# A change to a kernel

A Trainium2 kernel in raw Bass. Each change is traced through the code before it is run; then its result is given, and at the end why.

## The inputs

From the reference program:

~~~python
kernel_name = 'mk_gnn_preln_d4_gnn_r8_78c9fd'
~~~

The reference program's inputs, by name, type and shape:

~~~text
x: float32 [6250, 64]
src: int32 [206250]
dst: int32 [206250]
edge_type_16: int32 [206250]
edge_type_32: int32 [206250]
edge_weight: float32 [206250]
L1_gnn_beta: float32 [2]
L2_gnn_weight: float32 [16, 64, 64]
L3_gnn_basis: float32 [30, 64, 64]
L3_gnn_coeff: float32 [32, 30]
L3_gnn_self_weight: float32 [64, 64]
L3_gnn_bias: float32 [64]
~~~

## The kernel

This version passes the check below. Parts that the changes do not touch are left out, as marked.

~~~python
import concourse.bass as bass
from concourse import mybir
from contextlib import ExitStack
F32 = mybir.dt.float32
BF16 = mybir.dt.bfloat16
I32 = mybir.dt.int32
ALU = mybir.AluOpType
ACT = mybir.ActivationFunctionType
AX = mybir.AxisListType.X
P = 128
ITEMS = 6
RING = 6
LONG = 12
THREE = 3
CREDIT = 16
D = 64
ROW = D + 1
FIELDS = 6
BIG = float(2 ** 100)
# ... lines 20 to 25 stand in the diff
class Plan:
    def __init__(self, nodes, edges, rel_a, rel_b, bases):
        self.nodes, self.edges = nodes, edges
        self.rel_a, self.rel_b, self.bases = rel_a, rel_b, bases
        self.blocks = -(-nodes // P)
        self.last = nodes - (self.blocks - 1) * P
        self.lanes, self.cols = P, -(-edges // P)
        self.full, self.left = edges // self.cols, edges % self.cols
# ... lines 34 to 43 left out
        self.groups = -(-most // ITEMS)
        self.items = self.groups * ITEMS
        assert self.last < P, "a row behind the last node serves the padding"
        self.loops = (self.groups - RING) // RING - 1
        self.loops -= 2 + self.loops % 2
        first = RING * (self.loops + 1)
        for r in range(self.loops):
            assert self.whole_by(r) <= RING * (r + 1)
        self.rest, at = {}, 0
        for r in range(self.loops, self.blocks - 2):
            at = max(self.whole_by(r) - first, at)
# ... lines 55 to 57 left out
        assert at <= self.groups - first
        self.ends_last = range(self.blocks - 2, self.blocks)
    def whole_by(self, r):
        return self.groups if r >= self.blocks - 2 else -(-(-(-(r + 1) * self.items // (self.blocks - 1))) // ITEMS)
# ... lines 62 to 64 left out
class At:
    def __init__(self, g):
        self.g = g
        self.turn, self.part = g // LONG, g % LONG // RING
        self.rnd, self.slot = g // RING, g % RING
        self.two, self.three = g % 2, g % 3
class Piece:
    def __init__(self, rnd, slot):
        self.g, self.slot, self.two = rnd * TURNS + slot, slot, slot % 2
def gnn_program(nc, x, src, dst, type_a, type_b, weight, beta, w_a, basis, coeff, w_self, bias, out):
    pl = Plan(x.shape[0], src.shape[0], w_a.shape[0], coeff.shape[0], basis.shape[0])
    NB, LANES, COLS, NI, NG = pl.blocks, pl.lanes, pl.cols, pl.items, pl.groups
    CH = pl.stage
    FULL = NB - 1
    def scratch(name, shape, dt=F32):
        return nc.dram_tensor(name, shape, dt).ap()
    bins_dst = scratch("bins_dst", (P * NI, FIELDS), I32)
    tables = [scratch(f"table{k}", (NB * P, D if k == 0 else ROW)) for k in range(3)]
    table_a = scratch("table_a", (NB * P * pl.rel_a, D))
    table_b = scratch("table_b", (NB * P * pl.rel_b, D))
    rel_w = scratch("rel_w", (pl.rel_b, D, D))
# ... lines 86 to 91 stand in the diff
            return ctx.enter_context(nc.sbuf_tensor(name, shape, dt))
        def sem(name):
            return ctx.enter_context(nc.semaphore(name))
        WCOLS = (pl.rel_a + pl.rel_b + 1) * D
        ZW = max(8 * COLS, 2 * NB * D + NB * ROW + (RING + 2) * ITEMS * ROW,
                 2 * NB * D + WCOLS)
        Z = sb("Z", [P, ZW])
        PAIR = ITEMS * ROW
        SPAN = (NB + ITEMS - 1) * ROW
        pay_d = sb("pay_d", [P, max(COLS * (FIELDS + 1), 2 * SPAN + CHUNK, NB * ROW + 8 * 512)], I32)
        PC = pl.piece
        weights = sb("weights", [P, max(3 * WCOLS // 2, COLS)])
        pd = sb("pd", [P, max(NI * FIELDS, 2 * D * D)], I32)
        def zcol(k, dt=F32):
            return Z[0:LANES, k * COLS:(k + 1) * COLS].bitcast(dt) if dt != F32 else Z[0:LANES, k * COLS:(k + 1) * COLS]
        src_c, dst_c, typ_c = zcol(0, I32), zcol(1, I32), zcol(2, I32)
        wgt_c, pos_c, tmp_c, earlier = zcol(3), zcol(5), zcol(6), zcol(7)[0:NB, :]
        bin_c, hot_c = zcol(4, BF16)[:, 0:COLS], zcol(4, BF16)[:, COLS:2 * COLS]
        tmp_i, lane_i = zcol(6, I32), zcol(5, I32)
# ... lines 111 to 113 left out
        typ_b = weights[0:LANES, 0:COLS].bitcast(I32)
# ... lines 115 to 119 left out
        assert o + 2 * PC * NB <= NI * FIELDS
        exp_3 = Z[:, COLS:COLS + 3 * COLS // 2].bitcast(BF16).rearrange("p (k c) -> p k c", k=3)
        low_c, high_c = hot_c, bin_c
        item_tmp = Z[:, 6 * COLS:6 * COLS + NI]
        slot_d = sb("slot_d", [P, 2, CH, FIELDS + 1], I32)
        PADS = max(c for c in range(1, 300) if NI % c == 0)
        pads = sb("pads", [P, PADS * FIELDS], I32)
        padi = pads[:, :].rearrange("p (n f) -> p n f", f=FIELDS)
        padf = pads[:, :].bitcast(F32).rearrange("p (n f) -> p n f", f=FIELDS)
        pdi = pd[:, 0:NI * FIELDS].rearrange("p (n f) -> p n f", f=FIELDS)
        pdf = pd[:, 0:NI * FIELDS].bitcast(F32).rearrange("p (n f) -> p n f", f=FIELDS)
# ... lines 131 to 142 left out
        rows = Z[:, o:o + RING * ITEMS * ROW].rearrange("p (s j f) -> p s j f", s=RING, j=ITEMS)
# ... lines 144 to 173 left out
        before = sb("before", [P, P])
# ... lines 175 to 194 left out
        cand = sb("cand", [P, P])
        node_max = sb("node_max", [P, P])
# ... lines 197 to 266 left out
        p_pair = ps[:, 3:6, 0:ITEMS * ROW]
# ... lines 268 to 282 left out
        RUNS = [min(THREE, CH - c) for c in range(0, CH, THREE)]
        RUN_COLS, LAST_RUN = [sum(RUNS[k::2]) for k in range(2)], (len(RUNS) - 1) % 2
# ... lines 285 to 295 left out
        table_made, table_stored = sem("table_made"), sem("table_stored")
# ... lines 297 to 300 left out
        blk_steps = [sem(f"blk_step{k}") for k in range(1, 16)]
        blk_root = sem("blk_root")
        blk_turned, ht_kept = sem("blk_turned"), sem("ht_kept")
        self_made, part_made, part_kept = sem("self_made"), sem("part_made"), sem("part_kept")
        half_stored = [sem(f"half_stored{h}") for h in range(4)]
        half_gathered = [sem(f"half_gathered{s}") for s in range(RING)]
# ... lines 307 to 312 stand in the diff
        dst_rows, multiplied, dotted, scored, scored_b = sem("dst_rows"), sem("multiplied"), sem("dotted"), sem("scored"), sem("scored_b")
        spread, group_max, max_made, top_made, risen = sem("spread"), sem("group_max"), sem("max_made"), sem("top_made"), sem("risen")
        keep_made, edge_max, shift_made, exp_made = sem("keep_made"), sem("edge_max"), sem("shift_made"), sem("exp_made")
        msg_made, summed = sem("msg_made"), sem("summed")
        tile_cleared, mass_made = sem("tile_cleared"), sem("mass_made")
        lift_made, low_made = sem("lift_made"), sem("low_made")
        added = sem("added")
        def done(n):
            return n + 1 + CREDIT
        EDGE, AGNN, PLAIN = "edge", "agnn", "plain"
        class Pass:
            def __init__(self, kind, every, gather, column=0, table=None):
                self.p = every
                self.kind, self.column, self.table = kind, column, table
                self.every = every * NG
                self.gather = gather * NG
                self.nth = gather
                self.softmax, self.scaled = kind == AGNN, kind != PLAIN
                self.local = pdf[:, :, 1]
            def gathers(self, at):
                return self.nth * -(-(NG - at.slot) // RING) + at.rnd
        p_edge = Pass(EDGE, 0, 0, 0, tables[0])
        p_agnn = [Pass(AGNN, 1, 1, 0, tables[1]), Pass(AGNN, 2, 2, 0, tables[2])]
        p_plain = [Pass(PLAIN, 3, 3, 4, table_a), Pass(PLAIN, 4, 4, 5, table_b)]
        def packed(at, j):
            two = at.known[j // 2]
            return (two - (two >> 12) * 4096, two >> 12)[j % 2]
        def first_place(at):
            return packed(at, 0).with_bounds(min_val=0, max_val=(NB - 1) * ROW)
        def offset_of(at, j):
            return packed(at, j).with_bounds(min_val=0, max_val=j * ROW) if j else 0
        def read_places(eng, at, words):
            at.known = nc.values_load_multi_w_load_instructions(
                packs[0:1, bass.ds(at.g * (ITEMS // 2), words)], engines=[eng.engine], min_val=0, max_val=2 ** 24 - 1,
                skip_runtime_bounds_check_because="places of blocks, packed")[1]
        def run_pass(eng, steps, count=NG, blocks=None):
            low, high = min(o for o, _ in steps), max(o for o, _ in steps)
            first = -low + RING
            assert first + RING * pl.loops + high <= count
            def turn(i):
                for off, step in steps:
                    if 0 <= i + off < count:
                        step(At(i + off))
            for i in range(-high, first):
                turn(i)
            for t in range(pl.loops):
                for k in range(RING):
                    turn(first + t * RING + k)
                    for step in blocks.get(k, ()):
                        step(Rank(t, t * RING + (RING - 1)))
            for j, i in enumerate(range(first + RING * pl.loops, count - low)):
                turn(i)
                for r, k in pl.rest.get(j, ()):
                    for step in blocks.get(k, ()):
                        step(Rank(r, pl.whole_by(r) - 1, r - pl.loops + 1))
            for r in pl.ends_last:
                for k in range(RING):
                    for step in blocks.get(k, ()):
                        step(Rank(r, NG - 1, r - pl.loops + 1))
        def run_pieces(eng, step):
            with eng.Fori(0, COLS // PC // TURNS) as t:
                for k in range(TURNS):
                    step(Piece(t, k))
# ... lines 376 to 378 left out
        WIDTH = {2: 256, 3: 512}
        PARTS = {2: pl.rel_a * D // WIDTH[2], 3: pl.rel_b * D // WIDTH[3]}
        HALVES = {2: pl.rel_a * D // 512, 3: pl.rel_b * D // 512}
# ... lines 382 to 396 left out
        def table_stores(k):
            return 16 * (1 + k * NB)
# ... lines 399 to 407 left out
        def _(sp):
# ... lines 409 to 422 left out
            sp.dma_start(bins_dst.rearrange("(p k n) f -> p k (n f)", p=P, n=PADS),
                         pads[:, :].unsqueeze(1).to_broadcast([P, NI // PADS, PADS * FIELDS])).then_inc(pads_stored, 16)
            sp.dma_start(basis_sb, basis.rearrange("b i o -> b (i o)")).then_inc(loaded_basis, 16)
            sp.dma_start(coeff_t[:, :], coeff.rearrange("r b -> b r"), allow_slow_non_contiguous=True).then_inc(loaded_basis, 16)
            sp.dma_start(bias_sb[:, :], bias.unsqueeze(0).to_broadcast([P, D])).then_inc(loaded_small, 16)
            sp.dma_start(beta_sb[:, :], beta.unsqueeze(0).to_broadcast([P, 2])).then_inc(loaded_small, 16)
            def stage(n, s):
                sp.dma_start(slot_d[0:LANES, s, :, :], payd[:, bass.ds((n * 2 + s) * CH, CH), :]).then_inc(staged[s], 16)
            for part, end in enumerate(pl.ends):
                sp.wait_ge(pay_ready, part + 1)
                first = pl.ends[part - 1] if part else 1
# ... lines 434 to 436 left out
                with sp.Fori(0, end - first) as t:
                    for s in range(2):
                        sp.wait_ge(scattered[s][LAST_RUN], (t + first) * (16 * RUN_COLS[LAST_RUN]))
                        stage(t + first, s)
# ... lines 441 to 446 left out
            sp.dma_start(pd[:, 0:NI * FIELDS], bins_dst.rearrange("(p n) f -> p (n f)", p=P)).then_inc(bins_loaded_d, 16)
            sp.wait_ge(local_kept, LOCAL_TURNS)
            sp.dma_start(locals_[0:FULL_TURNS * P * P].rearrange("(c n l) -> n c l", n=P, l=P), local_t[:, 0:FULL_TURNS, :]).then_inc(local_stored, 16)
            if NI % P:
                sp.dma_start(locals_[FULL_TURNS * P * P:NI * P].rearrange("(n l) -> n l", l=P),
                             local_t[0:NI % P, FULL_TURNS, :]).then_inc(local_stored, 16)
            sp.wait_ge(local_stored, LOCAL_STORES)
            def node_of(r):
                return nc.values_load_multi_w_load_instructions(
                    node_of_rank[0:1, r:r + 1], engines=[sp.engine], min_val=0, max_val=(NB - 1) * P,
                    skip_runtime_bounds_check_because="nodes of blocks")[1][0]
            sp.wait_ge(table_made, 1)
            for r in range(FULL):
                known = node_of(r).with_bounds(min_val=0, max_val=(NB - 2) * P)
                sp.dma_start(x_sb[:, r, :], x[bass.ds(known, P), :]).then_inc(x_reloaded, 16)
            sp.dma_start(x_sb[0:pl.last, FULL, :], x[FULL * P:, :]).then_inc(x_reloaded, 16)
# ... lines 463 to 468 stand in the diff
                    sp.dma_start(local_row[:, s, :], locals_[s * CHUNK:(s + 1) * CHUNK].unsqueeze(0).to_broadcast([P, CHUNK])).then_inc(local_loaded[s], 16)
            def store_rows(p, r):
                rank = Rank(r, 0, max(r - pl.loops + 1, 0))
# ... lines 472 to 505 stand in the diff
                if r < FULL:
# ... lines 507 to 512 stand in the diff
            nc.gpsimd.iota(iota[:, :], pattern=[[1, WIDE]], base=0, channel_multiplier=0,
                           allow_small_or_imprecise_dtypes=True).then_inc(iota_made, 1)
            nc.gpsimd.iota(lane[:, :], pattern=[[0, 1]], base=0, channel_multiplier=1,
                           allow_small_or_imprecise_dtypes=True).then_inc(iota_made, 1)
            g = nc.gpsimd
            g.memset(padi[:, :, 0], pl.nodes)
# ... lines 519 to 523 left out
            def scatter(n, s):
                pool.wait_ge(staged[s], (n + 1) * 16)
                for c in range(CH):
                    run, last = c // THREE, c % THREE == THREE - 1 or c == CH - 1
                    if last and run:
                        pool.wait_ge(scattered[s][(run - 1) % 2], (n * RUN_COLS[(run - 1) % 2] + sum(RUNS[(run - 1) % 2:run:2])) * 16)
                    elif last and n + s:
                        pool.wait_ge(scattered[1 - s][LAST_RUN], (n + s) * RUN_COLS[LAST_RUN] * 16)
                    nc.gpsimd.indirect_dma_start(
                        bins_dst, bass.IndirectOffsetOnAxis(ap=slot_d[0:LANES, s, c, FIELDS:FIELDS + 1], axis=0),
# ... lines 534 to 541 left out
            def gather(ps_):
                used = msg_made if ps_.scaled else summed
                width = ROW if ps_.softmax else D
                for g in range(NG):
                    at, ago = At(g), At(g - 1) if g else None
                    pool.wait_ge(used, done(g + (ps_.gather if ps_.scaled else ps_.every) - RING))
                    for j in range(ITEMS):
                        if j == THREE - 1 and ago:
# ... lines 550 to 555 stand in the diff
                                (half_gathered if j < THREE else gathered)[at.slot], 16)
            pool.wait_ge(bins_loaded_d, 16)
            for k, ps_ in enumerate([p_edge] + p_agnn):
                pool.wait_ge(table_stored, table_stores(k))
                gather(ps_)
            for k, ps_ in enumerate(p_plain):
                for h in range(HALVES[k + 2]):
                    pool.wait_ge(half_stored[h], 16 * NB * (k + 1 if h < HALVES[2] else 1) + 1)
                gather(ps_)
        @block.scalar
        def _(act):
            for s in (hot_t_made, hot_32_made, pen_made, fallen, keep_made, exp_made, mass_made):
                act.sem_inc(s, CREDIT + NG)
# ... lines 569 to 582 left out
            def work(ps_):
                e = ps_.every
                def penalty(at):
                    act.wait_ge(local_loaded[at.part], 16 * ((ps_.p - 1) * LOADS[at.part] + at.turn + 1))
                    nc.scalar.activation(pen_t[:, at.slot, :], local_row[:, at.part, at.slot * ITEMS * P:(at.slot + 1) * ITEMS * P],
                                         ACT.Abs, bias=less_lane[:, 0:1], scale=BIG).then_inc(pen_made, 1)
                def narrow_hots(at):
                    act.wait_ge(pen_made, done(e + at.g))
                    nc.scalar.activation(hot_t[:, at.slot, :, :].rearrange("p j e -> p (j e)"), pen_t[:, at.slot, :], ACT.Relu,
                                         bias=ones[:, 0:1], scale=-1.0 / BIG).then_inc(hot_t_made, 1)
                def wide_hots(at):
                    act.wait_ge(dst_rows, done(e + at.g - 2))
                    nc.scalar.activation(hot_32[:, at.two, :, :].rearrange("p j e -> p (j e)"), pen_t[:, at.slot, :], ACT.Relu,
                                         bias=ones[:, 0:1], scale=-1.0 / BIG).then_inc(hot_32_made, 1)
                def exponentials(at):
                    act.wait_ge(shift_made, done(e + at.g))
                    nc.scalar.activation(p_exp[:, at.two, :], shifted[:, at.two, :], ACT.Exp).then_inc(exp_made, 1)
                    nc.scalar.activation(msg[:, at.two, :, D], shifted[:, at.two, :], ACT.Exp).then_inc(mass_made, 1)
                def falls(at):
                    act.wait_ge(risen, done(e + at.g))
                    nc.scalar.activation(fall[:, at.two, :], rise[:, at.three, :], ACT.Relu, scale=-1.0).then_inc(fallen, 1)
                def factors(at):
                    act.wait_ge(fallen, done(e + at.g))
                    nc.scalar.activation(keep[:, at.slot, :], fall[:, at.two, :], ACT.Exp, scale=-1.0).then_inc(keep_made, 1)
                def tile_clear(at):
                    if at.g > 1:
                        act.wait_ge(added, done(e + at.g - 2))
                        nc.scalar.copy(p_items[at.two].rearrange("p (j f) -> p j f", j=ITEMS),
                                       zeros[:, 0:ROW].unsqueeze(1).to_broadcast([P, ITEMS, ROW])).then_inc(tile_cleared, 1)
# ... lines 612 to 646 left out
                def part_copied(c):
                    def one(at):
                        act.wait_ge(part_made, part_of(p, at, c + 1))
                        half = c * WIDTH[p] // 512
                        if spare_of(at) == 0 and c * WIDTH[p] % 512 == 0:
                            act.wait_ge(half_stored[half], (at.n + (p == 3 and half < HALVES[2]) * NB) * 16 + 1)
# ... lines 653 to 692 left out
            act.dma_start(tables[0].rearrange("(b p) f -> p b f", p=P), tab_0).then_inc(table_stored, 16)
# ... lines 694 to 698 left out
        def _(dve):
            for s in (factor_kept, hot_f_made, msg_made, added):
                dve.sem_inc(s, CREDIT)
            for s in (multiplied, dotted, scored, group_max, max_made, top_made, risen, shift_made, scored_b, lift_made, low_made):
                dve.sem_inc(s, CREDIT + NG)
# ... lines 704 to 750 left out
            def hot_col(turn, b, cut):
                dve.wait_ge(hot_col_used, turn - TURNED + CREDIT + 1)
                v.tensor_scalar(hot_cols[turn % TURNED][:, cut], bin_c[:, cut], float(b), None, ALU.is_equal).then_inc(hot_col_made, 1)
# ... lines 754 to 776 left out
            is_wide = nc.values_load_multi_w_load_instructions(
                wide[0:1, 0:1], engines=[dve.engine], min_val=0, max_val=1,
                skip_runtime_bounds_check_because="the result of a comparison")[1][0]
            with dve.If(is_wide == 1):
                dve.wait_ge(hot_col_used, WIDE_AT + CREDIT)
                dve.wait_ge(loaded_src, EACH)
                for k, (keys, less) in enumerate(((src_c, out_w), (dst_c, in_w))):
# ... lines 784 to 787 left out
                    with dve.Fori(0, NB) as b:
                        turn = k * NB + b
                        with dve.Fori(0, P) as n:
# ... lines 791 to 797 left out
                            v.reduce_max(cand[:, bass.ds(n, 1)], tmp_c, AX).then_inc(reduced, 1)
                            dve.wait_ge(reduced, i + 1)
                        v.engine_nop().then_inc(cand_made, 1)
                        dve.wait_ge(cand_turned, turn + 1)
                        v.reduce_max(block_max[:, :], p_max[:, 0:P], AX).then_inc(block_max_made, 1)
                        dve.wait_ge(block_max_made, turn + 1)
                        dve.wait_ge(node_max_spread, turn + 1)
                        v.tensor_copy(node_max[:, :], p_max[:, 0:P]).then_inc(node_max_kept, 1)
                        dve.wait_ge(node_max_kept, turn + 1)
# ... lines 807 to 837 left out
            for part, (start, end) in enumerate(zip([0] + pl.ends, pl.ends)):
# ... lines 839 to 849 left out
                def take_ranks(b):
                    turn = part * NB + b
                    dve.wait_ge(hot_col_used, NB + turn + CREDIT + 1)
                    if turn:
                        dve.wait_ge(ranks_taken, turn)
                    v.tensor_tensor(pos_c[:, cut], pos_c[:, cut], p_rank[:, turn % 2, 0:n], ALU.max).then_inc(ranks_taken, 1)
# ... lines 856 to 908 left out
            def piece(at):
# ... lines 910 to 916 left out
                v.tensor_tensor(parted[:, at.slot, 0:PC * 3 * NB].rearrange("p (c k b) -> p c k b", c=PC, k=3),
# ... lines 918 to 940 left out
            def work(ps_):
                e = ps_.every
                link(v.tensor_copy(numbers_2 if ps_.softmax else numbers_7, iota[:, 0:P]))
                def items(a, at):
                    return a[:, bass.ds(at.g * ITEMS, ITEMS)]
                def one_hots(at):
                    nodes = items(ps_.local, at).unsqueeze(2).to_broadcast([P, ITEMS, P])
                    every = (numbers_2 if ps_.softmax else numbers_7).unsqueeze(1).to_broadcast([P, ITEMS, P])
                    if ps_.softmax:
                        dve.wait_ge(summed, done(e + at.g - 3))
                        v.tensor_tensor(hot_f[:, at.three, :, :], every, nodes, ALU.is_equal).then_inc(hot_f_made, 1)
                    else:
                        dve.wait_ge(summed, done(e + at.g - 3))
                        v.tensor_tensor(hot_d[:, at.three, :, :], every, nodes, ALU.is_equal).then_inc(hot_f_made, 1)
                    if ps_.kind == EDGE:
                        v.tensor_copy(p_factor[:, at.three, :], items(pdf[:, :, 3], at)).then_inc(factor_kept, 1)
                def multiply(at):
                    dve.wait_ge(half_gathered[at.slot], (ps_.gathers(at) + 1) * (16 * THREE))
                    dve.wait_ge(gathered[at.slot], (ps_.gathers(at) + 1) * (16 * THREE))
                    if at.g < 3:
                        dve.wait_ge(dst_rows, done(e + at.g))
                    v.tensor_tensor(prod[:, at.two, :, :], rows[:, at.slot, :, 0:D], p_row[:, at.two, :, :],
                                    ALU.mult).then_inc(multiplied, 1)
                def dot_products(at):
                    dve.wait_ge(multiplied, done(e + at.g))
                    v.reduce_sum(dot[:, at.two, :], prod[:, at.two, :, :], AX).then_inc(dotted, 1)
                def scores(at):
                    dve.wait_ge(dotted, done(e + at.g))
                    v.tensor_tensor(score[:, at.three, :], dot[:, at.two, :], rows[:, at.slot, :, D], ALU.mult).then_inc(scored, 1)
                def lifts(at):
                    dve.wait_ge(scored, done(e + at.g))
                    v.tensor_scalar(lifted[:, at.two, :], score[:, at.three, :], lift[:, ps_.nth - 1:ps_.nth], None,
                                    ALU.add).then_inc(lift_made, 1)
                def hot_scores(at):
                    dve.wait_ge(lift_made, done(e + at.g))
                    v.tensor_tensor(hot_score[:, at.two, :, :], hot_f[:, at.three, :, :],
                                    lifted[:, at.two, :].unsqueeze(2).to_broadcast([P, ITEMS, P]), ALU.mult).then_inc(scored_b, 1)
                def group_maxima(at):
                    dve.wait_ge(spread, done(e + at.g))
                    v.reduce_max(gmax[:, at.two, :].rearrange("p (a j) -> p a j", a=2),
                                 p_v[:, :, 0:HALF * P].rearrange("p a (j e) -> p a j e", j=HALF), AX).then_inc(group_max, 1)
                def lowers(at):
                    dve.wait_ge(group_max, done(e + at.g))
                    v.tensor_scalar(lowered[:, at.two, :], gmax[:, at.two, :], lift[:, ps_.nth - 1:ps_.nth], None,
                                    ALU.subtract).then_inc(low_made, 1)
                def run_at(at, k):
                    k = (at.slot * ITEMS + k) % (RING * ITEMS)
                    return run[:, k:k + 1]
                def new_maxima(at):
                    o = at.slot * ITEMS
                    dve.wait_ge(low_made, done(e + at.g))
                    v.tensor_tensor_scan(run[:, o:o + ITEMS], items(fresh_b[:, 0, :], at), lowered[:, at.two, :], run_at(at, -1),
                                         ALU.add, ALU.max).then_inc(max_made, 1)
                def tops(at):
                    o = at.slot * ITEMS
                    back = slice(o + ITEMS - 2, o - 1 if o else None, -1)
                    dve.wait_ge(max_made, done(e + at.g))
                    v.tensor_tensor_scan(run[:, back], items(fresh_b[:, 1, :], at)[:, 0:ITEMS - 1], run[:, back], run_at(at, ITEMS - 1),
                                         ALU.add, ALU.max).then_inc(top_made, 1)
                def rises(at):
                    dve.wait_ge(top_made, done(e + at.g))
                    v.tensor_tensor(rise[:, at.three, :], run_at(at, -1), run_at(at, 0), ALU.subtract).then_inc(risen, 1)
                def less_maxima(at):
                    dve.wait_ge(edge_max, done(e + at.g))
                    v.tensor_tensor(shifted[:, at.two, :], score[:, at.three, :], p_tops[1 - at.two], ALU.subtract).then_inc(shift_made, 1)
                def messages(at):
                    if ps_.softmax:
                        dve.wait_ge(exp_made, done(e + at.g))
                        to, factor = msg[:, at.two, :, :], p_exp[:, at.two, :]
                    else:
                        to, factor = msg_d[:, at.three, :, :], p_factor[:, at.three, :]
                        dve.wait_ge(half_gathered[at.slot], (ps_.gathers(at) + 1) * (16 * THREE))
                        dve.wait_ge(gathered[at.slot], (ps_.gathers(at) + 1) * (16 * THREE))
                        v.tensor_copy(to[:, :, D], items(pdf[:, :, 2], at))
                        dve.wait_ge(factor_kept, done(at.g))
                    v.tensor_tensor(to[:, :, 0:D], rows[:, at.slot, :, 0:D],
                                    factor.unsqueeze(2).to_broadcast([P, ITEMS, D]), ALU.mult).then_inc(msg_made, 1)
                def sums_added(at):
                    dve.wait_ge(added, done(e + at.g - 1))
                    read_places(dve, at, 1)
                    dve.wait_ge(summed, done(e + at.g))
                    of_blocks = acc[:, bass.ds(first_place(at), PAIR)]
                    v.scalar_tensor_tensor(out=of_blocks, in0=of_blocks, scalar=keep[:, at.slot, :],
# ... lines 1024 to 1026 left out
                def x_of(rank):
                    return x_flat[:, bass.ds(rank.n * D, D)]
                def whole(rank):
                    rank.place = rank.n * ROW
                    dve.wait_ge(added, done(e + rank.last))
                    return acc[:, bass.ds(rank.place, D)], acc[:, bass.ds(rank.place + D, 1)]
                def cleared(rank, k):
                    of_block = acc[:, bass.ds(rank.place, ROW)]
# ... lines 1035 to 1042 left out
                def row_free(rank):
                    dve.wait_ge(table_stored, (rank.n * 16 if not rank.spare else 0) + table_stores(p))
                def with_factor(rank, k, column):
                    if ps_.softmax:
# ... lines 1047 to 1051 left out
                    then(rank, k + 1, v.tensor_scalar(tabs[:, rank.spare, D:ROW], blk_c[:, 3:4], beta_sb[:, column:column + 1], None, ALU.mult))
                def unit_row(rank, k):
                    to = unit[:, bass.ds(rank.place, D)]
# ... lines 1055 to 1134 left out
                def direct_sums(at):
                    dve.wait_ge(added, done(e + at.g - 1))
                    read_places(dve, at, 1)
                    dve.wait_ge(summed, done(e + at.g))
# ... lines 1139 to 1143 left out
                elif ps_.kind == EDGE:
                    dve.wait_ge(table_made, 1)
                    dve.wait_ge(table_stored, 16)
# ... lines 1147 to 1187 left out
            for h in range(HALVES[2]):
                dve.wait_ge(half_stored[h], 16 * NB + 1)
            v.memset(rows[:, :, :, D], 1.0).then_inc(ones_set, 1)
# ... lines 1191 to 1193 left out
        def _(pe):
            pe.sem_inc(summed, CREDIT)
            for s in (dst_rows, spread, edge_max):
                pe.sem_inc(s, CREDIT + NG)
# ... lines 1198 to 1218 left out
            is_wide = nc.values_load_multi_w_load_instructions(
                wide[0:1, 0:1], engines=[pe.engine], min_val=0, max_val=1,
                skip_runtime_bounds_check_because="the result of a comparison")[1][0]
            counts(GUARD_AT + 1, WIDE_AT)
            with pe.If(is_wide == 1):
                with pe.Fori(0, 2 * NB) as b:
                    pe.wait_ge(cand_made, b + 1)
                    mm(p_max[:, 0:P], cand[:, :], ident[:, :], start=True, stop=True).then_inc(cand_turned, 1)
# ... lines 1227 to 1235 left out
            for part, (start, end) in enumerate(zip([0] + pl.ends, pl.ends)):
                pe.wait_ge(from_made, part + 1)
                begin, n = start * 2 * CH, (end - start) * 2 * CH
                for b in range(NB):
                    turn = part * NB + b
                    hot = hot_cols[(NB + turn) % TURNED]
                    pe.wait_ge(hot_col_made, NB + turn + 1)
                    if turn > 1:
                        pe.wait_ge(ranks_taken, turn - 1)
# ... lines 1245 to 1276 left out
            def work(ps_):
                e = ps_.every
                def rows_of_destinations(at):
                    read_places(pe, at, ITEMS // 2)
                    pe.wait_ge(hot_32_made, done(e + at.g))
                    if at.g > 2:
                        pe.wait_ge(shift_made, done(e + at.g - 3))
                    for j in range(ITEMS):
                        place = (first_place(at) + offset_of(at, j)).with_bounds(min_val=0, max_val=(NB - 1) * ROW)
                        of_block = unit[:, bass.ds(place, D)]
                        last = mm(p_row[:, at.two, j, :], hot_32[:, at.two, j, :], of_block, start=True, stop=True)
                    last.then_inc(dst_rows, 1)
                def spread_scores(at):
                    pe.wait_ge(scored_b, done(e + at.g))
# ... lines 1291 to 1294 left out
                def maxima_of_edges(at):
                    pe.wait_ge(top_made, done(e + at.g))
                    for j in range(ITEMS):
                        k = at.slot * ITEMS + j
                        last = mm(p_tops[1 - at.two][:, j:j + 1], hot_t[:, at.slot, j, :], run[:, k:k + 1], start=True, stop=True)
# ... lines 1300 to 1302 left out
                def sums_per_item(at):
                    to = p_items[at.two]
                    read_places(pe, at, ITEMS // 2)
                    if at.g < 2:
                        pe.wait_ge(added, done(e + at.g - 2))
                        opened(to)
                        pe.wait_ge(mass_made, done(e + at.g))
                    else:
                        pe.wait_ge(tile_cleared, (p - 1) * (NG - 2) + at.g - 1)
                    pe.wait_ge(msg_made, done(ps_.gather + at.g))
                    for j in range(ITEMS):
                        last = mm(to[:, bass.ds(offset_of(at, j), ROW)], hot_f[:, at.three, j, :], msg[:, at.two, j, :],
                                  start=False, stop=at.g > 1 or j == ITEMS - 1, skip_group_check=at.g > 1)
                    last.then_inc(summed, 1)
                def sums_per_node(at):
                    if not ps_.scaled:
                        pe.wait_ge(hot_f_made, done(e + at.g))
                    read_places(pe, at, ITEMS // 2)
                    pe.wait_ge(added, done(e + at.g - 3))
                    opened(p_pair[:, at.three, :])
                    if ps_.scaled:
                        pe.wait_ge(msg_made, done(ps_.gather + at.g))
                    else:
                        pe.wait_ge(half_gathered[at.slot], (ps_.gathers(at) + 1) * (16 * THREE))
                        pe.wait_ge(gathered[at.slot], (ps_.gathers(at) + 1) * (16 * THREE))
                    for j in range(ITEMS):
                        given = msg_d[:, at.three, j, :] if ps_.scaled else rows[:, at.slot, j, :]
                        last = mm(p_pair[:, at.three, bass.ds(offset_of(at, j), ROW)], hot_d[:, at.three, j, :], given,
                                  start=False, stop=j == ITEMS - 1)
                    last.then_inc(summed, 1)
                p = ps_.p
                def turn_block(rank):
                    turned = OPS[p] - (p == 3)
                    pe.wait_ge(blk_step(turned), step_of(p, rank, turned))
                    if p == 2:
# ... lines 1338 to 1351 left out
                def part_product(c):
                    n = len(p_part[p])
                    ago = n if c >= n else c + PARTS[p] - max(q for q in range(PARTS[p]) if q % n == c)
                    def one(rank):
                        pe.wait_ge(ht_kept, block_of(p, rank) + 1)
                        pe.wait_ge(part_kept, part_of(p, rank, c + 1 - ago))
# ... lines 1358 to 1364 left out
                if ps_.softmax:
# ... lines 1366 to 1408 left out
~~~

## The check

Each version is built for the chip and then run in the instruction-level simulator with its race detector on. The run must end, and the outputs must be finite and agree with the reference within bounds. A version can fail by a data race, a semaphore race, a deadlock, NaN or inf, wrong values, a read of memory that it has not written, or a refusal by the build. The simulator fills memory that was never written with NaN and refuses most reads of bytes that still belong to an earlier tile. The race detector takes semaphore waits and drains, with what follows from them, as order. Queue order serves between TensorE's matmuls and transposes, except in the row-tile case below; on another engine it does not order a compute instruction's write after an earlier compute instruction's read, whatever the distance. It also counts as data races, when nothing orders them, two engines on one PSUM bank and 32-partition quadrant, reads included; two matmuls from different row tiles of one tiling mode into one bank and quadrant; and two Pool instructions in which different Q7 cores both read or both write the same 16 partitions, the cores being counted from each operand's start partition. A wait on an engine's compute instruction covers its earlier compute instructions. Most reads of SBUF or PSUM bytes last written under another tensor's name are refused, padding included.

## Change 1, to the kernel above

~~~diff
--- before.py
+++ after.py
@@ -20,6 +20,7 @@
 MARK = float(2 ** 20)
 LN_EPS = 1e-5
 TURNS = 4
+BATCH = 8
 NORM_EPS = 1e-12
 TINY = 2e-38
 RANGE = 40.0
@@ -86,6 +87,9 @@
     CHUNK = RING * ITEMS * P
     FULL_TURNS = NI // P
     locals_ = scratch("locals_", ((FULL_TURNS + 1) * P * P,), BF16)
+    FIRST = (25, 25, 30, 28, 21)
+    TAKEN = [range(first, NG - 20, 2 * RING) for first in FIRST]
+    fetched = scratch("fetched", (sum(len(t) for t in TAKEN), P, ROW))
     ctx = ExitStack()
     with ctx:
         def sb(name, shape, dt=F32):
@@ -307,6 +311,8 @@
         gathered = [sem(f"gathered{s}") for s in range(RING)]
         local_turned, local_kept, local_stored = sem("local_turned"), sem("local_kept"), sem("local_stored")
         local_loaded = [sem("local_loaded0"), sem("local_loaded1")]
+        indices_loaded = sem("indices_loaded")
+        row_fetched = [sem(f"row_fetched{k}") for k in range(12)]
         hot_t_made, hot_32_made, pen_made, fallen = sem("hot_t_made"), sem("hot_32_made"), sem("pen_made"), sem("fallen")
         hot_f_made = sem("hot_f_made")
         factor_kept = sem("factor_kept")
@@ -463,6 +469,44 @@
             def chunk(every, c, s, size):
                 sp.wait_ge(pen_made, done(every + (c - 1) * RING - 1))
                 sp.dma_start(local_row[:, s, 0:size], locals_[bass.ds(c * CHUNK, size)].unsqueeze(0).to_broadcast([P, size])).then_inc(local_loaded[s], 16)
+            index_of = [cand, node_max]
+            def indices(ps_):
+                groups = TAKEN[ps_.p]
+                step = 2 * RING * ITEMS
+                first = groups[0] * ITEMS + ITEMS - 1
+                of_items = bins_dst.rearrange("(l i) f -> i l f", l=P)[first:first + (len(groups) - 1) * step + 1:step, :, ps_.column]
+                sp.dma_start(index_of[ps_.p % 2][0:len(groups), :].bitcast(I32), of_items,
+                             allow_slow_non_contiguous=True).then_inc(indices_loaded, 16)
+            def half_fetched(ps_, turn):
+                t, half = turn // 2, turn % 2
+                if t >= len(TAKEN[ps_.p]):
+                    return
+                if turn == 0:
+                    sp.wait_ge(indices_loaded, 16 * (ps_.p + 1))
+                    if ps_.scaled:
+                        sp.wait_ge(table_stored, table_stores(ps_.p))
+                    else:
+                        for h in range(HALVES[ps_.p - 1]):
+                            sp.wait_ge(half_stored[h], 16 * NB * (ps_.p - 2 if h < HALVES[2] else 1) + 1)
+                n = sum(len(TAKEN[q]) for q in range(ps_.p)) + t
+                width = ROW if ps_.softmax else D
+                for first in range(half * P // 2, (half + 1) * P // 2, BATCH):
+                    known = nc.values_load_multi_w_load_instructions(
+                        index_of[ps_.p % 2][t:t + 1, first:first + BATCH].bitcast(I32), engines=[sp.engine], min_val=0,
+                        max_val=ps_.table.shape[0] - 1, skip_runtime_bounds_check_because="rows of edges or the row of the padding")[1]
+                    for k in range(BATCH):
+                        sp.dma_start(fetched[n, first + k:first + k + 1, 0:width],
+                                     ps_.table[bass.ds(known[k], 1), :]).then_inc(row_fetched[n % 12], 16)
+            def into_ring(ps_, turn):
+                t = turn // 2 - 1
+                if turn % 2 or not 0 <= t < len(TAKEN[ps_.p]):
+                    return
+                at = At(TAKEN[ps_.p][t])
+                n = sum(len(TAKEN[q]) for q in range(ps_.p)) + t
+                width = ROW if ps_.softmax else D
+                sp.wait_ge(row_fetched[n % 12], (n // 12 + 1) * P * 16)
+                sp.wait_ge(msg_made if ps_.scaled else summed, done(at.g + (ps_.gather if ps_.scaled else ps_.every) - RING))
+                sp.dma_start(rows[:, at.slot, ITEMS - 1, 0:width], fetched[n, :, 0:width]).then_inc(gathered[at.slot], 16)
             def first_chunks(every):
                 sp.wait_ge(pen_made, done(every - 1))
                 for s in range(2):
@@ -472,34 +516,52 @@
                 known = node_of(r)
                 sp.wait_ge(blk_step(OPS[p]), step_of(p, rank, OPS[p]))
                 sp.dma_start(tables[p + 1][bass.ds(known, P), :], tabs[:, rank.spare, :]).then_inc(table_stored, 16)
-            def store_halves(p, r):
+            def store_halves(p, r, chunk_between=None):
                 rank = Rank(r, 0, max(r - pl.loops + 1, 0))
                 view = (table_a, table_b)[p - 2].rearrange("(n r) f -> n (r f)", n=NB * P)
                 known = node_of(r)
                 for h in range(HALVES[p]):
+                    if h and chunk_between:
+                        chunk(*chunk_between)
                     sp.wait_ge(part_kept, part_of(p, rank, (h + 1) * 512 // WIDTH[p]))
                     sp.dma_start(view[bass.ds(known, P), h * 512:(h + 1) * 512],
                                  stg[p - 2][spare_of(rank)][:, h * 512:(h + 1) * 512]).then_inc(half_stored[h], 16)
+            def chunk_of(every, c):
+                return every, c, c % 2, min(CHUNK, NI * P - c * CHUNK)
             first_chunks(NG)
+            indices(p_edge)
+            indices(p_agnn[0])
             for r in range(NB):
                 store_rows(0, r)
+                into_ring(p_edge, r)
+                half_fetched(p_edge, r)
             chunks = -(-NG // RING)
-            for c in range(2, chunks):
-                chunk(NG, c, c % 2, min(CHUNK, NI * P - c * CHUNK))
-                store_rows(1, c - 2)
-            for r in range(chunks - 2, NB - 2):
+            chunk(*chunk_of(NG, 2))
+            for r in range(NB - 2):
+                if r + 3 < chunks:
+                    chunk(*chunk_of(NG, r + 3))
                 store_rows(1, r)
+                into_ring(p_agnn[0], r)
+                if r == 0:
+                    indices(p_agnn[1])
+                half_fetched(p_agnn[0], r)
             first_chunks(2 * NG)
             for r in range(NB - 2, NB):
                 store_rows(1, r)
-            for c in range(2, chunks):
-                chunk(2 * NG, c, c % 2, min(CHUNK, NI * P - c * CHUNK))
-                if c >= 3:
-                    store_halves(2, c - 3)
-            for r in range(chunks - 3, NB):
-                store_halves(2, r)
+            for c in range(2, 4):
+                chunk(*chunk_of(2 * NG, c))
+            for r in range(NB):
+                store_halves(2, r, chunk_of(2 * NG, r + 4) if r + 4 < chunks else None)
+                into_ring(p_agnn[1], r)
+                if r == 0:
+                    indices(p_plain[0])
+                half_fetched(p_agnn[1], r)
             for r in range(NB):
                 store_halves(3, r)
+                into_ring(p_plain[0], r)
+                if r == 0:
+                    indices(p_plain[1])
+                half_fetched(p_plain[0], r)
             for r in range(NB):
                 known = node_of(r).with_bounds(min_val=0, max_val=(NB - 2) * P) if r < FULL else None
                 sp.wait_ge(blk_step(OPS[4]), step_of(4, Rank(r, 0), OPS[4]))
@@ -507,6 +569,8 @@
                     sp.dma_start(out[bass.ds(known, P), :], x_sb[:, r, :]).then_inc(out_stored, 16)
                 else:
                     sp.dma_start(out[FULL * P:, :], x_sb[0:pl.last, FULL, :]).then_inc(out_stored, 16)
+                into_ring(p_plain[1], r)
+                half_fetched(p_plain[1], r)
             sp.wait_ge(out_stored, 16 * NB)
         @block.gpsimd
         def _(pool):
@@ -550,6 +614,8 @@
                             pool.wait_ge(half_gathered[ago.slot], (ps_.gathers(ago) + 1) * (16 * THREE))
                         if j == ITEMS - 1 and ago:
                             pool.wait_ge(gathered[ago.slot], (ps_.gathers(ago) + 1) * (16 * THREE))
+                        if j == ITEMS - 1 and g in TAKEN[ps_.p]:
+                            continue
                         nc.gpsimd.indirect_dma_start(
                             rows[:, at.slot, j, 0:width], None, ps_.table,
                             bass.IndirectOffsetOnAxis(ap=pdi[:, g * ITEMS + j, ps_.column:ps_.column + 1], axis=0)).then_inc(
~~~

### Trace

1. Hunks in order.
   - `BATCH = 8`.
   - `FIRST`, `TAKEN`: per pass, every twelfth group from 25, 25, 30, 28 or 21, stopping before NG-20. DRAM scratch `fetched`.
   - Semaphores `indices_loaded` (one) and `row_fetched` (twelve).
   - SP helpers: `indices` writes `cand` or `node_max`; `half_fetched` copies single table rows into `fetched`; `into_ring` writes `rows[:, slot, 5, 0:width]` and increments `gathered[slot]`.
   - `store_halves` may issue a local chunk between halves; the SP loops are reordered around the helpers.
   - Pool skips item 5 of taken groups.

2. Count on `gathered`. Ordinarily Pool adds 3 × 16 for j = 3, 4, 5. For g = 25 (slot 1, rnd 4) Pool now adds 32 and SP 16, so the total is still 48. Does an SP increment mix with the preceding round? `into_ring` waits `done(g + gather - RING)` on `msg_made`, and the producer of that message waited for the full 48 of group 19. Readers wait for the whole 48 of group 25. Both contributors are needed, so this closes.

3. Overwriting ring item 5. Scaled passes read `rows` on DVE in `multiply`, `scores` and `messages`. `msg_made` comes from the last of these, and a wait covers earlier DVE work. The plain passes wait on PE's `summed`. Pool itself waits on the same semaphore at the same count. The plain copy has width D, leaving the ones in column D alone. This closes on the wait line.

4. `fetched`. Turns 0 and 1 write rows 0-63 and 64-127 of t = 0; turn 2 reads them in `into_ring`. Each row adds 16, so 128 rows give 2048, exactly `P * 16` for n < 12. At that wait only rows of n have been issued on that semaphore, since n + 12 is far later. Middle trip: turn 4 waits for t = 1, written at turns 2 and 3. Last trip: for FIRST = 25, t < (NG-45)/12, so the final `into_ring` turn is below NG/6 - 5. The passing code has more than NG/6 - 2 blocks, because its loops start at `chunks - 2` and run to `NB - 2`. Every taken group is therefore reached. Width is ROW or D on both sides.

5. Could SP and the ring block each other? Turn 2 stores block 2, then supplies group 25; turn 4 supplies group 37. In the steady loop a block follows every six groups, and group 25 + 12t is paired with rank 2 + 2t, at about turn `first + 12 + 12t`. The step offsets that fix how far group 25 lies behind block 2 are in left-out lines. No cycle is visible in the printed part, and none is assumed.

6. `chunk_between`. Chunks 2 and 3 go first, then chunk r + 4 after half 0 of block r. This needs HALVES[2] of at least 2. `pen_made` for chunk 4 needs group 17 of the pass, which the pipeline passes early. No failure can be shown from printed lines.

7. `cand` and `node_max` as index buffers. Earlier uses are PE and DVE work in the wide branch; SP has waited on `table_made` before the new loads. Their completion with respect to that wait lies partly in left-out lines. Index rows 0 to len-1 are all written by the DMA before reads, provided the wait proves it. Re-use of `cand` for pass 2 comes after pass 0's last `into_ring`, and the `row_fetched` waits of that pass's `into_ring` calls together need every copy whose address came from `cand`.

8. Does the wait prove it? SP issues:
   - `indices(p_edge)`: `indices_loaded` + 16 into `cand`.
   - `indices(p_agnn[0])`: `indices_loaded` + 16 into `node_max`.

   Nothing waits between them. Then `store_rows(0, 0)` waits on `blk_step`, which says nothing about either DMA. `half_fetched(p_edge, 0)` waits for `16 * (0 + 1)` = 16. At that point up to 32 increments may be arriving from two DMAs. The Trainium skill's DMA page states that a DMA's 16 is a sum of separate engine completions, that completion is not FIFO per issuing engine, and that two DMAs in flight on one semaphore can let a wait pass before the first landed. So 16 can be made of, say, 8 of one and 8 of the other, and `values_load` then reads `cand` unproven.

9. Is this closed elsewhere? The printed SP lines contain no earlier wait on `indices_loaded`. The next wait, 16 × 2 = 32, stands after `indices(p_agnn[1])` at r = 0, so three DMAs' 48 can meet it. The waits of 48 (agnn[1]) and 64 (plain[0]) have the same form, each issued after the next pass's load. Only the last, 80, asks for everything.

10. Do the other new waits share this? `table_stored` at agnn[0] asks 16(1 + NB) after `store_rows(1, 0)` was issued. `row_free` holds block 0 of that pass until `table_stores(1)` is reached, so the earlier stores are complete by then. `half_stored` at plain[0] asks 16·NB + 1 after `store_halves(3, 0)`; `part_copied` for p = 3, n = 0 already waited for NB · 16 + 1 on halves shared with pass 2. Both close, unlike `indices_loaded`.

11. Weighing. The ring hand-over and `fetched` counts hold. The shared `indices_loaded` is met on SP's first fetch in the edge pass, on every schedule in which order is judged by waits: a wait for 16 with two unordered 16s behind it. The consequent unordered read of `cand` is the same fault, but the wait met by mixed increments is its first form. A stall from unprinted step offsets remains a lesser possibility. The forecast is a semaphore race.

Verdict before the run: it fails with a semaphore race (chance of passing: 22 in 100).

### Result

The version failed with a semaphore race.

~~~text
SemaphoreRace: SP (I-612) waits for semaphore $215 indices_loaded >= 16, which can be met by SP (I-600) (incremented it to 16) and also by SP (I-601) (incremented it to 32): on hardware the wait may pass after either.
~~~

## Trying a fix

Step 8 found it: I-600 is `indices(p_edge)`, I-601 `indices(p_agnn[0])`, and I-612 is the wait for 16 on `indices_loaded`. With one shared semaphore and these wait values, each load must follow the wait for its predecessor. Step 9's later waits have the same slip, so every next-pass load moves behind `half_fetched`.

~~~diff
--- before.py
+++ after.py
@@ -531,9 +531,10 @@
             first_chunks(NG)
             indices(p_edge)
-            indices(p_agnn[0])
             for r in range(NB):
                 store_rows(0, r)
                 into_ring(p_edge, r)
                 half_fetched(p_edge, r)
+                if r == 0:
+                    indices(p_agnn[0])
             chunks = -(-NG // RING)
             chunk(*chunk_of(NG, 2))
@@ -543,7 +544,7 @@
                 store_rows(1, r)
                 into_ring(p_agnn[0], r)
+                half_fetched(p_agnn[0], r)
                 if r == 0:
                     indices(p_agnn[1])
-                half_fetched(p_agnn[0], r)
             first_chunks(2 * NG)
             for r in range(NB - 2, NB):
@@ -554,13 +555,13 @@
                 store_halves(2, r, chunk_of(2 * NG, r + 4) if r + 4 < chunks else None)
                 into_ring(p_agnn[1], r)
+                half_fetched(p_agnn[1], r)
                 if r == 0:
                     indices(p_plain[0])
-                half_fetched(p_agnn[1], r)
             for r in range(NB):
                 store_halves(3, r)
                 into_ring(p_plain[0], r)
+                half_fetched(p_plain[0], r)
                 if r == 0:
                     indices(p_plain[1])
-                half_fetched(p_plain[0], r)
             for r in range(NB):
                 known = node_of(r).with_bounds(min_val=0, max_val=(NB - 2) * P) if r < FULL else None
~~~

At each wait for 16 * (p + 1), exactly p + 1 loads have been issued, and the next increment follows that wait on SP. Counts, buffers and the number of semaphores stay the same. Reuse of `cand` and `node_max` still follows the last `row_fetched` wait of the pass that used them. The remaining risk is a hidden fault: a stall between SP and the ring, or a race in the index buffers. A pass is more likely than not. Chance of passing: 66 in 100.

The patched version stopped with an error in the simulator.

~~~text
RuntimeError: Attempt to update semaphore #205 gathered1 but it's being used by a software dma
~~~

### A second try, on top of the first

The first fault is gone; the run now shows another one that it hid. #205 is `gathered1`, that is `gathered[1]`. Pool's indirect DMAs, which are software DMAs, increment it, and the change lets SP's `into_ring` DMA add 16 to it as well, first for group 25 in slot 1. The simulator refuses that update. Step 2 checked only the total of 48.

This repair takes SP's completion off `gathered`, counts 16 less there for every group taken so far on that slot, and makes the readers of `rows` wait for SP's write too. `row_fetched[n % 12]` belongs to SP alone, so it can carry one more 16, making 129 * 16 per use. The waits in `multiply`, `messages`, `sums_per_node` and Pool's `gather` change accordingly.

~~~diff
--- before.py
+++ after.py
@@ -338,4 +338,12 @@
             def gathers(self, at):
                 return self.nth * -(-(NG - at.slot) // RING) + at.rnd
+            def gathered_by(self, at):
+                taken = sum(1 for q in range(self.p + 1) for g in TAKEN[q] if g % RING == at.slot and (q < self.p or g <= at.g))
+                return (self.gathers(at) + 1) * (16 * THREE) - 16 * taken
+            def wait_rows(self, eng, at):
+                eng.wait_ge(gathered[at.slot], self.gathered_by(at))
+                if at.g in TAKEN[self.p]:
+                    n = sum(len(TAKEN[q]) for q in range(self.p)) + TAKEN[self.p].index(at.g)
+                    eng.wait_ge(row_fetched[n % 12], (n // 12 + 1) * (P + 1) * 16)
         p_edge = Pass(EDGE, 0, 0, 0, tables[0])
         p_agnn = [Pass(AGNN, 1, 1, 0, tables[1]), Pass(AGNN, 2, 2, 0, tables[2])]
@@ -505,7 +513,7 @@
                 n = sum(len(TAKEN[q]) for q in range(ps_.p)) + t
                 width = ROW if ps_.softmax else D
-                sp.wait_ge(row_fetched[n % 12], (n // 12 + 1) * P * 16)
+                sp.wait_ge(row_fetched[n % 12], (n // 12 * (P + 1) + P) * 16)
                 sp.wait_ge(msg_made if ps_.scaled else summed, done(at.g + (ps_.gather if ps_.scaled else ps_.every) - RING))
-                sp.dma_start(rows[:, at.slot, ITEMS - 1, 0:width], fetched[n, :, 0:width]).then_inc(gathered[at.slot], 16)
+                sp.dma_start(rows[:, at.slot, ITEMS - 1, 0:width], fetched[n, :, 0:width]).then_inc(row_fetched[n % 12], 16)
             def first_chunks(every):
                 sp.wait_ge(pen_made, done(every - 1))
@@ -615,5 +623,5 @@
                             pool.wait_ge(half_gathered[ago.slot], (ps_.gathers(ago) + 1) * (16 * THREE))
                         if j == ITEMS - 1 and ago:
-                            pool.wait_ge(gathered[ago.slot], (ps_.gathers(ago) + 1) * (16 * THREE))
+                            pool.wait_ge(gathered[ago.slot], ps_.gathered_by(ago))
                         if j == ITEMS - 1 and g in TAKEN[ps_.p]:
                             continue
@@ -1024,5 +1032,5 @@
                 def multiply(at):
                     dve.wait_ge(half_gathered[at.slot], (ps_.gathers(at) + 1) * (16 * THREE))
-                    dve.wait_ge(gathered[at.slot], (ps_.gathers(at) + 1) * (16 * THREE))
+                    ps_.wait_rows(dve, at)
                     if at.g < 3:
                         dve.wait_ge(dst_rows, done(e + at.g))
@@ -1078,5 +1086,5 @@
                         to, factor = msg_d[:, at.three, :, :], p_factor[:, at.three, :]
                         dve.wait_ge(half_gathered[at.slot], (ps_.gathers(at) + 1) * (16 * THREE))
-                        dve.wait_ge(gathered[at.slot], (ps_.gathers(at) + 1) * (16 * THREE))
+                        ps_.wait_rows(dve, at)
                         v.tensor_copy(to[:, :, D], items(pdf[:, :, 2], at))
                         dve.wait_ge(factor_kept, done(at.g))
@@ -1392,5 +1400,5 @@
                     else:
                         pe.wait_ge(half_gathered[at.slot], (ps_.gathers(at) + 1) * (16 * THREE))
-                        pe.wait_ge(gathered[at.slot], (ps_.gathers(at) + 1) * (16 * THREE))
+                        ps_.wait_rows(pe, at)
                     for j in range(ITEMS):
                         given = msg_d[:, at.three, j, :] if ps_.scaled else rows[:, at.slot, j, :]
~~~

Only Pool's DMAs now increment `gathered`, and the lowered counts match the DMAs it issues. `row_fetched[n % 12]` is used again only after SP has waited on `msg_made` or `summed` past the reader of n, so mixed increments are ordered. No semaphore is added. The risks are a left-out wait on `gathered` that keeps the old count, which would deadlock, and a stall between SP and the ring. Chance of passing: 64 in 100.

The patched version passed the check.

The passing run confirms both patches together; the version was not run on a chip. They cure both faults, giving up the issue of each next pass's index load ahead of the wait for the earlier one, and SP's share of `gathered`. The second try's "Step 2 checked only the total of 48" is wrong: that step also asked about "the preceding round". Its risk of left-out waits was a guess. A third half would still repeat `chunk(*chunk_between)`.

## Why change 1 failed

The check requires that, of two DMAs' increments on one semaphore, one which a wait does not count be ordered after that wait, or after the increments that it counts. Before the change neither `indices_loaded` nor its loads existed, so there was no such count to mix.

The second rule comes from the simulator's refusal: a semaphore that Pool's software DMAs are using takes no update from SP's DMA. Before the change the printed increments of `gathered` all came from Pool's indirect DMAs. Moving SP's completion to a semaphore of SP's own DMAs meets that rule, and the readers then need both waits.

A chip could be harmed by the first fault too: SP could read stale `cand` words as row addresses, and the runtime bounds check is skipped. The runs do not show what a chip would do with the second.

The trace in hindsight. Step 8 decided the first fault, and step 9's later counts recompute correctly. Step 2's "this closes" and step 11's claim that the ring hand-over holds are false: the count of 48 balanced, but the simulator refuses SP's update of a semaphore that Pool's software DMAs use. The first run reported only the race.

Step 6's condition is too weak: `if h and chunk_between:` issues the chunk once for every half after the first, so a third half would load it twice. While chunks remain to be issued, HALVES[2] must be exactly 2, not at least 2.

Step 5 left the step offsets open, step 6 HALVES[2], and step 7 part of the order on `cand`. Step 10 used `row_free` although the lines that call it are left out. The passing run found no fault from these doubts in the patched version; it proves nothing about the left-out lines one by one.

To carry over. When prefetch DMAs for successive passes share one semaphore, compare every wait value with the total issued before that wait. If the next load is issued ahead of the wait, and nothing else orders its increment after the earlier load's, the count no longer identifies the earlier load. When work moves to another engine, check also who may increment its semaphore: a total that balances is not enough where software DMAs already use it.
